# A change to a kernel

A Trainium2 kernel in raw Bass. Each change is traced through the code before it is run; then its result is given, and at the end why.

## The inputs

From the reference program:

~~~python
kernel_name = 'mk_xattn_ffn_d1_seqx_r2_80f759'
_drawn_inputs = setup_inputs
def setup_inputs(seed: int=0):
    np.random.seed(seed)
    _w = jnp.asarray
    def _rec_inputs():
        import jax
        import jax.numpy as jnp
        _rk = jax.random.key(seed)
        x = -0.000125 + 0.9999 * jax.random.normal(jax.random.fold_in(_rk, 1), (8, 100, 512), jnp.float32)
        _lenS = 100 - jax.random.randint(jax.random.fold_in(_rk, 7), (8,), 0, max(1, 100 // 4) + 1, jnp.int32)
        _lenS2 = 722 - jax.random.randint(jax.random.fold_in(_rk, 8), (8,), 0, max(1, 722 // 4) + 1, jnp.int32)
        _ctx_1024P = jax.random.normal(jax.random.fold_in(_rk, 11), (8, 16, 512), jnp.float32)
        _ctx_1024c = jax.random.dirichlet(jax.random.fold_in(_rk, 511), 0.3 * jnp.ones((16,), jnp.float32), (8, 722))
        _ctx_1024t = jnp.einsum('bsk,bkd->bsd', _ctx_1024c, _ctx_1024P)
        _ctx_1024t = _ctx_1024t * jax.lax.rsqrt(jnp.mean(jnp.square(_ctx_1024t)) + 1e-12) * 0.953939
        ctx_1024 = -1.78809e-06 + 0.0312453 * (_ctx_1024t + 0.3 * jax.random.normal(jax.random.fold_in(_rk, 611), (8, 722, 512), jnp.float32))
        return (x, ctx_1024)
    x, ctx_1024 = _rec_inputs()
    def _L0_xattn_setup():
        import jax, jax.numpy as jnp
        import numpy as np
        E, T, H, F = (16, 1024, 512, 2048)
        key = jax.random.key(seed)
        kx, k1, k2, k3 = jax.random.split(key, 4)
        s = 1.0 / np.sqrt(H)
        return {'x': jax.random.normal(kx, (E, T, H), dtype=jnp.float32), 'w1': jax.random.normal(k1, (E, F, H), dtype=jnp.float32) * s, 'v1': jax.random.normal(k2, (E, F, H), dtype=jnp.float32) * s, 'w2': jax.random.normal(k3, (E, F, H), dtype=jnp.float32) * s}
    _L0_xattn_all = _L0_xattn_setup()
    _L0_xattn_in = {k: v for k, v in _L0_xattn_all.items() if k in ()}
    del _L0_xattn_all
    def _L0_ffn_setup():
        import jax, jax.numpy as jnp
        import numpy as np
        B, S, D, F, E = (2, 1024, 512, 1024, 16)
        key = jax.random.key(seed)
        k = jax.random.split(key, 4)
        scale1 = float(np.sqrt(2.0 / D))
        scale2 = float(np.sqrt(2.0 / F))
        return {'h': jax.random.normal(k[0], (B, S, D), dtype=jnp.float32), 'router_w': jax.random.normal(k[1], (D, E), dtype=jnp.float32) * (1.0 / np.sqrt(D)), 'w1': jax.random.normal(k[2], (E, D, F), dtype=jnp.float32) * scale1, 'b1': jnp.zeros((E, F), dtype=jnp.float32), 'w2': jax.random.normal(k[3], (E, F, D), dtype=jnp.float32) * scale2, 'b2': jnp.zeros((E, D), dtype=jnp.float32)}
    _L0_ffn_all = _L0_ffn_setup()
    _L0_ffn_in = {k: v for k, v in _L0_ffn_all.items() if k in ('router_w', 'w1', 'b1', 'w2', 'b2')}
    del _L0_ffn_all
    return {'x': x, 'ctx_1024': ctx_1024, 'L0_ffn_router_w': _L0_ffn_in['router_w'], 'L0_ffn_w1': _L0_ffn_in['w1'], 'L0_ffn_b1': _L0_ffn_in['b1'], 'L0_ffn_w2': _L0_ffn_in['w2'], 'L0_ffn_b2': _L0_ffn_in['b2']}
def setup_inputs(seed=0):
    import zlib
    import numpy as np
    out = dict(_drawn_inputs(seed))
    spreads = {'L0_ffn_b1': (0.0, 0.416), 'L0_ffn_b2': (0.0, 0.407)}
    factors = {}
    for name, (base, spread) in spreads.items():
        noise = np.random.default_rng([zlib.crc32(name.encode()), seed]).standard_normal(out[name].shape)
        drawn = base * np.exp(spread * noise) if base else spread * noise
        out[name] = jnp.asarray(drawn.astype(out[name].dtype))
    for name, factor in factors.items():
        out[name] = (out[name] * factor).astype(out[name].dtype)
    return out
~~~

## The kernel

This version passes the check below. Parts that the changes do not touch are left out, as marked.

~~~python
# ... lines 1 to 4 stand in the diff
F32 = mybir.dt.float32
I32 = mybir.dt.int32
U32 = mybir.dt.uint32
ALU = mybir.AluOpType
ACT = mybir.ActivationFunctionType
AX = mybir.AxisListType
P = 128
NB, T, D, S = 8, 100, 512, 722
E, F = 16, 1024
TOK = NB * T
KD = D // P
KF = F // P
SC = -(-S // P)
CW = [min(P, S - P * c) for c in range(SC)]
# ... lines 19 to 27 stand in the diff
C_ID, C_ONE = 0, P
C_TRI = C_ONE + P
C_EM = C_TRI + T
# ... lines 31 to 55 left out
def build(nc, x, ctx_main, ctx_rest, router, w1, b1, w2, b2, consts, out):
    t_rows = nc.dram_tensor("t_rows", (TOK, D), F32).ap()
    xw_rows = nc.dram_tensor("xw_rows", (2 * TOK, XW), F32).ap()
    xw_by_token = xw_rows.rearrange("(n h) d -> n h d", h=2)
    out_halves = out.rearrange("b t (h d) -> (b t h) d", h=2)
    with ExitStack() as stack:
        def sb(name, shape, dt=F32):
            return stack.enter_context(nc.sbuf_tensor(name, shape, dt))
        def sem(name):
            return stack.enter_context(nc.semaphore(name))
        def sems(name, n):
            return [sem(f"{name}{i}") for i in range(n)]
        W1 = sb("W1", [P, SLOTS, KD, F])
        W2 = sb("W2", [P, SLOTS, KF, D])
# ... lines 70 to 83 stand in the diff
        bn_t, ag_t, ve_t, rs_t = sb("bn_t", [T, 6]), sb("ag_t", [T, 2]), sb("ve_t", [T, 1]), sb("rs_t", [T, 1])
        top, cand, who, gate = sb("top", [T, 1]), sb("cand", [T, E]), sb("who", [T, 1]), sb("gate", [T, 1])
        hot, hot_sum, hot_all = sb("hot", [T, E]), sb("hot_sum", [T, E]), sb("hot_all", [T, NB, E])
        rank_tmp, rank, over = sb("rank_tmp", [T, E]), sb("rank", [T, 1]), sb("over", [T, NTHR])
        quot, quot_all, rest = sb("quot", [T, 1]), sb("quot_all", [T, NB]), sb("rest", [T, 1])
        row_hot = sb("row_hot", [T, NB, BLK])
        cnt_over = ctxT[:, 0, 0:E * NTHR].rearrange("p (e n) -> p e n", e=E)
        before = ctxT[:, 1, 0:E * E].rearrange("p (e n) -> p e n", e=E)
        start_tok = ctxT[0:T, 2, 0:NB * E].rearrange("p (b e) -> p b e", b=NB)
        blk_hot = ctxT[0:T, 3, 0:NB * NCOL].rearrange("p (b n) -> p b n", b=NB)
# ... lines 94 to 113 stand in the diff
        thr = con[:, C_THR:C_THR + NTHR]
        rows64, blks = con[0:T, C_PM:C_PM + BLK], con[0:T, C_BLK:C_BLK + NCOL]
        tok_low = con[0:T, C_TOK:C_TOK + NB]
# ... lines 117 to 134 stand in the diff
            sem(n) for n in ("s_hid", "s_x2", "s_top", "s_cand", "s_who", "s_hot"))
        s_sum, s_rank, s_over, s_quot, s_rest, s_rowhot, s_gate = (
            sem(n) for n in ("s_sum", "s_rank", "s_over", "s_quot", "s_rest", "s_rowhot", "s_gate"))
        s_table, s_blkhot, s_ids, s_g0 = sem("s_table"), sem("s_blkhot"), sem("s_ids"), sem("s_g0")
        s_table2, s_yb_used, s_y_free = sem("s_table2"), sem("s_yb_used"), sem("s_y_free")
        s_apart_v, s_apart_p = sem("s_apart_v"), sem("s_apart_p")
        s_bps, s_hp, s_hTp, s_y = sem("s_bps"), sem("s_hp"), sem("s_hTp"), sem("s_y")
        s_w1_used, s_w2_used = sem("s_w1_used"), sem("s_w2_used")
        s_blkT, s_act = sem("s_blkT"), sem("s_act")
        s_hc, s_hb, s_yb, s_yo = sem("s_hc"), sem("s_hb"), sem("s_yb"), sem("s_yo")
        s_at_t, s_at_x, s_at_out = sem("s_at_t"), sem("s_at_x"), sem("s_at_out")
# ... lines 146 to 231 stand in the diff
                last.then_inc(signal, 1)
            def logits(b):
                pe.wait_ge(s_tT, b + 1)
# ... lines 235 to 293 stand in the diff
            pe.wait_ge(s_blkhot, 1)
            for h in range(2):
                for b in range(NB):
# ... lines 297 to 309 stand in the diff
                    for h in range(2):
                        last = nc.tensor.matmul(p_y[BLK * h:BLK * h + BLK, 0:HD], hT[:, 2 * (c % 4) + c // 4, :],
# ... lines 312 to 321 stand in the diff
                    for h in range(2):
                        last = nc.tensor.matmul(p_h[BLK * h:BLK * h + BLK, :], blkT[:, k, :],
                                                W1[:, slot, k, D * h:D * h + D],
                                                start=(k == 0), stop=(k == KD - 1))
                last.then_inc(s_hp, 1)
                transpose_block(j + 1, s_w1_used if first else None)
                if before_slot is not None:
                    second_layer(j - 1, before_slot)
                pe.wait_ge(s_hc, j + 1)
                for c in range(4):
                    last = nc.tensor.transpose(p_hT[:, P * c:P * c + P], h_pre[:, P * c:P * c + P], ident)
                    if c == 0 and first and before_slot is not None:
# ... lines 334 to 342 stand in the diff
            second_layer(last, (E - 1) % SLOTS)
        @block.scalar
# ... lines 345 to 379 stand in the diff
            gate_tanh(NB - 1)
            def copy_block(j):
                act.wait_ge(s_bps, j + 1)
                nc.scalar.copy(blkT[:, :, :], p_blk[:, :].rearrange("p (k t) -> p k t", k=KD)[:, :, 0:BLK]).then_inc(s_blkT, 1)
# ... lines 384 to 391 left out
        def _(dve):
            def apart():
                dve.sem_inc(s_apart_v, 1)
            def norm(b, src, bn, ag, ve, rs, s_bn, s_ag, s_ve, s_rs, dst, signal):
                nc.vector.bn_stats(bn[:, :], src).then_inc(s_bn, 1)
                dve.wait_ge(s_bn, b + 1)
                apart()
                nc.vector.bn_aggr(ag[:, :], bn[:, :]).then_inc(s_ag, 1)
                dve.wait_ge(s_ag, b + 1)
# ... lines 401 to 409 stand in the diff
                dve.wait_ge(s_top, b + 1)
                nc.vector.scalar_tensor_tensor(out=cand[:, :], in0=p_lg[0:T, 0:E], scalar=top[:, 0:1], in1=e_low,
                                               op0=ALU.is_ge, op1=ALU.mult).then_inc(s_cand, 1)
                dve.wait_ge(s_cand, b + 1)
                nc.vector.tensor_reduce(who[:, :], cand[:, :], AX.X, ALU.min).then_inc(s_who, 1)
                dve.wait_ge(s_who, b + 1)
# ... lines 416 to 422 stand in the diff
                nc.vector.tensor_tensor(hot_sum[:, :], hot_sum[:, :], hot[:, :], ALU.add).then_inc(s_sum, 1)
                dve.wait_ge(s_rank, b + 1)
                nc.vector.tensor_scalar(over[:, :], thr[0:T], rank[:, 0:1], None, ALU.is_le).then_inc(s_over, 1)
                dve.wait_ge(s_over, b + 1)
                nc.vector.tensor_reduce(quot[:, :], over[:, :], AX.X, ALU.add).then_inc(s_quot, 1)
                dve.wait_ge(s_quot, b + 1)
                nc.vector.scalar_tensor_tensor(out=rest[:, :], in0=quot[:, :], scalar=-float(BLK), in1=rank[:, :],
                                               op0=ALU.mult, op1=ALU.add).then_inc(s_rest, 1)
                nc.vector.tensor_scalar(quot_all[:, bass.ds(b, 1)], quot[:, :], 1.0, None, ALU.mult)
                dve.wait_ge(s_rest, b + 1)
# ... lines 433 to 469 stand in the diff
            dve.wait_ge(s_table2, 1)
            nc.vector.tensor_reduce(extra[:, :], cnt_over, AX.X, ALU.add).then_inc(s_table2, 1)
# ... lines 472 to 475 left out
            nc.vector.tensor_reduce(start[:, :], before, AX.X, ALU.add).then_inc(s_table2, 1)
            dve.wait_ge(s_table2, 4)
            nc.vector.tensor_tensor(start[:, :], start[:, :], e_num, ALU.add).then_inc(s_table2, 1)
            dve.wait_ge(s_table2, 5)
            dve.wait_ge(s_rowhot, 2 * NB)
            nc.vector.tensor_tensor(start_tok, hot_all[:, :, :], start[0:T, :].unsqueeze(1).to_broadcast([T, NB, E]),
                                    ALU.mult).then_inc(s_table2, 1)
# ... lines 483 to 487 left out
            nc.vector.tensor_reduce(blk_of[:, :], start_tok, AX.X, ALU.add).then_inc(s_table2, 1)
            dve.wait_ge(s_table2, 7)
            nc.vector.tensor_tensor(blk_of[:, :], blk_of[:, :], quot_all[:, :], ALU.add).then_inc(s_table2, 1)
# ... lines 491 to 498 left out
            nc.vector.tensor_scalar(id_tok[:, :], p_rk[:, 0:NCOL], float(TOK), None, ALU.add).then_inc(s_ids, 1)
            nc.vector.tensor_scalar(id_half[:, :], p_rk[:, 0:NCOL], 2.0, halves, ALU.mult, ALU.add).then_inc(s_ids, 1)
# ... lines 501 to 522 stand in the diff
            last = blocks_of_experts(dve, unit)
            finish(last, (E - 1) % SLOTS)
        @block.gpsimd
        def _(pool):
            def apart():
                pool.sem_inc(s_apart_p, 1)
# ... lines 529 to 598 stand in the diff
    def laid(a, shape, order):
        return np.ascontiguousarray(np.transpose(np.reshape(np.asarray(a), shape), order))
# ... lines 601 to 620 left out
~~~

## The check

Each version is built for the chip and then run in the instruction-level simulator with its race detector on. The run must end, and the outputs must be finite and agree with the reference within bounds. A version can fail by a data race, a semaphore race, a deadlock, NaN or inf, wrong values, a read of memory that it has not written, or a refusal by the build. The simulator fills memory that was never written with NaN and refuses most reads of bytes that still belong to an earlier tile.

## Change 1, to the kernel above

~~~diff
--- before.py
+++ after.py
@@ -1,4 +1,5 @@
 from contextlib import ExitStack
+from itertools import chain
 import numpy as np
 import concourse.bass as bass
 from concourse import mybir
@@ -19,9 +20,10 @@
 SA = 3 * P
 BLK = 64
 MAXB = E - 1 + -(-(TOK - E + 1) // BLK)
-NCOL = MAXB + 1
+NCOL = MAXB + 2
 NTHR = TOK // BLK
-SLOTS = 4
+SLOTS = 3
+RING = 3
 HD = D // 2
 XW = HD + 1
 EPS = 1e-5
@@ -70,14 +72,14 @@
         con = sb("con", [P, C_ALL])
         rw = sb("rw", [P, KD, E])
         b1s = sb("b1s", [P, E, KF])
-        xin = sb("xin", [T, 2, D])
-        work = sb("work", [P, 2 * SC * D])
+        xin = sb("xin", [T, RING, D])
+        work = sb("work", [P, RING * SC * D])
         ctxT = sb("ctxT", [P, KD, S])
         xn = sb("xn", [T, D])
         xnT = sb("xnT", [P, KD, T])
         hid = sb("hid", [T, S])
         hidT = sb("hidT", [P, SC, T])
-        xw = sb("xw", [T, 2, 2, XW])
+        xw = sb("xw", [T, RING, 2, XW])
         tn = sb("tn", [T, D])
         tT = sb("tT", [P, KD, T])
         bn_x, ag_x, ve_x, rs_x = sb("bn_x", [T, 6]), sb("ag_x", [T, 2]), sb("ve_x", [T, 1]), sb("rs_x", [T, 1])
@@ -94,20 +96,22 @@
         extra, start, blk_of = sb("extra", [P, E]), sb("start", [P, E]), sb("blk_of", [T, NB])
         ends = sb("ends", [P, E + 1], I32)
         id_tok, id_half = sb("id_tok", [P, NCOL], U32), sb("id_half", [P, NCOL], U32)
-        at_t, at_x, at_out = sb("at_t", [P, 1], U32), sb("at_x", [P, 1], U32), sb("at_out", [P, 1], U32)
-        cxs = [work[:, SC * D * i:SC * D * (i + 1)].rearrange("p (c d) -> p c d", c=SC) for i in range(2)]
+        at_t, at_x, at_out = ([sb(f"{n}{i}", [P, 1], U32) for i in range(2)] for n in ("at_t", "at_x", "at_out"))
+        cxs = [work[:, SC * D * i:SC * D * (i + 1)].rearrange("p (c d) -> p c d", c=SC) for i in range(RING)]
         used = [0]
         def part2(n):
             used[0] += n
-            assert used[0] <= 2 * SC * D
+            assert used[0] <= RING * SC * D
             return work[:, used[0] - n:used[0]]
-        g_t = part2(D)
-        g_x = part2(XW)
+        g_t = [part2(D) for _ in range(2)]
+        g_x2 = part2(2 * XW)
+        g_x = [g_x2[:, XW * i:XW * i + XW] for i in range(2)]
         blkT = part2(KD * BLK).rearrange("p (k t) -> p k t", k=KD)
         h_pre = part2(D)
         hT = part2(KF * BLK).rearrange("p (c t) -> p c t", c=KF)
         y_b = part2(HD)
-        y_out = part2(HD)
+        y_out2 = part2(2 * HD)
+        y_out = [y_out2[:, HD * i:HD * i + HD] for i in range(2)]
         b2s = part2(SLOTS * HD).rearrange("p (s d) -> p s d", s=SLOTS)
         ident, ones = con[:, C_ID:C_ID + P], con[:, C_ONE:C_ONE + P]
         tri, e_low = con[0:T, C_TRI:C_TRI + T], con[0:T, C_EM:C_EM + E]
@@ -117,18 +121,20 @@
         e_before = con[:, C_LT:C_LT + E * E].rearrange("p (e n) -> p e n", e=E)
         e_num, halves, neg_half = con[:, C_E:C_E + E], con[:, C_HALF:C_HALF + 1], con[0:T, C_NH:C_NH + 1]
         bank = [stack.enter_context(nc.psum_tensor(f"bank{i}", [P, 512], F32)) for i in range(8)]
-        p_xa, p_xb, p_t, p_att, p_lg, p_rk = bank[0], bank[1], bank[2], bank[5], bank[6], bank[7]
-        p_c = bank[3:5]
+        p_xa, p_xb, p_t, p_att, p_lg = bank[0], bank[1], bank[2], bank[6], bank[7]
+        p_rk = p_lg[:, 64:128]
+        p_c = bank[3:6]
         p_h, p_hT, p_blk, p_y = bank[0], bank[1], bank[2], bank[5]
         s_con, s_out0 = sem("s_con"), sem("s_out0")
-        s_x, s_ctx = sems("s_x", 2), sems("s_ctx", 2)
+        s_x, s_ctx = sems("s_x_in", RING), sems("s_ctx", RING)
         s_w1, s_w2, s_b2 = sems("s_w1", SLOTS), sems("s_w2", SLOTS), sems("s_b2", SLOTS)
-        s_trow, s_xwrow = sem("s_trow"), sems("s_xwrow", 2)
+        s_trow, s_xwrow = sem("s_trow"), sems("s_xwrow", RING)
         s_x1ps, s_tps, s_cps, s_lgps = sem("s_x1ps"), sem("s_tps"), sem("s_cps"), sem("s_lgps")
         s_hps, s_xnps, s_att, s_rkps = sem("s_hps"), sem("s_xnps"), sem("s_att"), sem("s_rkps")
         s_cntps, s_idps = sem("s_cntps"), sem("s_idps")
-        s_gelu, s_tT, s_ctxT, s_hidT = sem("s_gelu"), sem("s_tT"), sem("s_ctxT"), sem("s_hidT")
+        s_gelu, s_tT, s_ctxA, s_hidT = sem("s_gelu"), sem("s_tT"), sem("s_ctxA"), sem("s_hidT")
         s_tanh, s_xnT = sem("s_tanh"), sem("s_xnT")
+        s_ctxD = sem("s_ctxD")
         s_bnx, s_agx, s_vex, s_rsx, s_xn = (sem(n) for n in ("s_bnx", "s_agx", "s_vex", "s_rsx", "s_xn"))
         s_bnt, s_agt, s_vet, s_rst, s_t = (sem(n) for n in ("s_bnt", "s_agt", "s_vet", "s_rst", "s_t"))
         s_hid, s_x2, s_top, s_cand, s_who, s_hot = (
@@ -146,86 +152,90 @@
         s_gt, s_gx, s_done = sem("s_gt"), sem("s_gx"), sem("s_done")
         block = stack.enter_context(nc.Block())
         def batches(eng, step):
-            step(0, 0, True, False)
-            with eng.Fori(0, (NB - 2) // 2) as i:
-                for u in range(2):
-                    step(2 * i + (1 + u), (1 + u) % 2, False, False)
-            step(NB - 1, (NB - 1) % 2, False, True)
+            step(0, 0, 0, True, False)
+            with eng.Fori(0, (NB - 2) // RING) as i:
+                for u in range(RING):
+                    step(RING * i + (1 + u), i + (1 + u) // RING, (1 + u) % RING, False, False)
+            step(NB - 1, (NB - 1) // RING, (NB - 1) % RING, False, True)
         def last_block(eng):
             return eng.value_load(ends[0:1, E:E + 1], min_val=E - 1, max_val=MAXB - 1)
         def blocks_of_experts(eng, unit):
-            def rest_of(e, slot, first, end):
+            def rest_of(e, rnd, slot, first, end):
                 with eng.If(end > first + 1):
                     with eng.Fori(first + 1, end) as j:
-                        unit(j, e, slot, slot, False)
-            def expert(e, slot):
+                        unit(j, e, rnd, slot, slot, False)
+            def expert(e, rnd, slot):
                 first = eng.value_load(ends[0:1, bass.ds(e - 1, 1)], min_val=1, max_val=MAXB - 1)
                 end = eng.value_load(ends[0:1, bass.ds(e, 1)], min_val=2, max_val=MAXB)
-                unit(first, e, slot, (slot - 1) % SLOTS, True)
-                rest_of(e, slot, first, end)
+                unit(first, e, rnd, slot, (slot - 1) % SLOTS, True)
+                rest_of(e, rnd, slot, first, end)
             end = eng.value_load(ends[0:1, 0:1], min_val=1, max_val=MAXB - E + 1)
-            unit(0, 0, 0, None, True)
-            rest_of(0, 0, 0, end)
+            unit(0, 0, 0, 0, None, True)
+            rest_of(0, 0, 0, 0, end)
             with eng.Fori(0, (E - 1) // SLOTS) as g:
                 for s in range(SLOTS):
-                    expert(SLOTS * g + (1 + s), (1 + s) % SLOTS)
-            for e in range(1 + SLOTS * ((E - 1) // SLOTS), E):
-                expert(e, e % SLOTS)
+                    expert(SLOTS * g + (1 + s), g + (1 + s) // SLOTS, (1 + s) % SLOTS)
+            assert (E - 1) % SLOTS == 0
             return last_block(eng)
         @block.sync
         def _(sp):
             def load_batch(b):
-                sp.dma_start(xin[:, b % 2, :], x[b]).then_inc(s_x[b % 2], 16)
-                sp.dma_start(cxs[b % 2][:, 0:SC - 1, :], ctx_main[b]).then_inc(s_ctx[b % 2], 16)
-                sp.dma_start(cxs[b % 2][0:CW[-1], SC - 1, :], ctx_rest[b]).then_inc(s_ctx[b % 2], 16)
+                r = b % RING
+                sp.dma_start(xin[:, r, :], x[b]).then_inc(s_x[r], 16)
+                sp.dma_start(cxs[r][:, 0:SC - 1, :], ctx_main[b]).then_inc(s_ctx[r], 16)
+                sp.dma_start(cxs[r][0:CW[-1], SC - 1, :], ctx_rest[b]).then_inc(s_ctx[r], 16)
+            def load_half(dst, src, signal):
+                n = dst.shape[1] // 2
+                for h in range(2):
+                    sp.dma_start(dst[:, n * h:n * h + n], src[:, n * h:n * h + n]).then_inc(signal, 16)
             load_batch(0)
             sp.dma_start(con[:, :], consts).then_inc(s_con, 16)
             sp.dma_start(rw[:, :, :], router).then_inc(s_con, 16)
             sp.dma_start(b1s[:, :, :], b1).then_inc(s_con, 16)
             load_batch(1)
+            load_batch(2)
             for b in range(NB):
-                if b % 2 == 0:
-                    sp.dma_start(W1[:, b // 2], w1[b // 2]).then_inc(s_w1[b // 2], 16)
-                else:
-                    sp.dma_start(W2[:, b // 2], w2[b // 2]).then_inc(s_w2[b // 2], 16)
-                if b + 2 < NB:
+                if b // 2 < SLOTS:
+                    W, w, signal = (W1, w1, s_w1) if b % 2 == 0 else (W2, w2, s_w2)
+                    load_half(W[:, b // 2], w[b // 2], signal[b // 2])
+                sp.wait_ge(s_t, b + 1)
+                sp.dma_start(t_rows[T * b:T * b + T, :], tn[:, :]).then_inc(s_trow, 16)
+                if b + RING < NB:
                     sp.wait_ge(s_att, b + 1)
                     sp.wait_ge(s_x2, b + 1)
-                    load_batch(b + 2)
-                sp.wait_ge(s_t, b + 1)
-                sp.dma_start(t_rows[T * b:T * b + T, :], tn[:, :]).then_inc(s_trow, 16)
+                    load_batch(b + RING)
                 sp.wait_ge(s_gate, b + 1)
-                sp.dma_start(xw_by_token[T * b:T * b + T], xw[:, b % 2]).then_inc(s_xwrow[b % 2], 16)
+                sp.dma_start(xw_by_token[T * b:T * b + T], xw[:, b % RING]).then_inc(s_xwrow[b % RING], 16)
             sp.wait_ge(s_att, NB)
             for s in range(SLOTS):
                 for h in range(2):
                     sp.dma_start(b2s[BLK * h:BLK * h + BLK, s], b2[s, h].partition_broadcast(BLK)
                                  ).then_inc(s_b2[s], 16)
+            def load_expert(e, rnd, s):
+                one = bass.ds(e, 1)
+                sp.wait_ge(s_w1_used, e - 1)
+                load_half(W1[:, s], w1[one].rearrange("o p k f -> (o p) k f"), s_w1[s])
+                sp.wait_ge(s_w2_used, e - 2)
+                sp.wait_ge(s_w1[s], 32 * rnd + 16)
+                load_half(W2[:, s], w2[one].rearrange("o p k f -> (o p) k f"), s_w2[s])
+                sp.wait_ge(s_yb_used, e - 2)
+                for h in range(2):
+                    sp.dma_start(b2s[BLK * h:BLK * h + BLK, s], b2[one, h].partition_broadcast(BLK)
+                                 ).then_inc(s_b2[s], 16)
             with sp.Fori(1, E // SLOTS) as g:
                 for s in range(SLOTS):
-                    e = SLOTS * g + s
-                    sp.wait_ge(s_w1_used, e - 2)
-                    sp.dma_start(W1[:, s], w1[bass.ds(e, 1)].rearrange("o p k f -> (o p) k f")
-                                 ).then_inc(s_w1[s], 16)
-                    sp.wait_ge(s_w2_used, e - 3)
-                    sp.dma_start(W2[:, s], w2[bass.ds(e, 1)].rearrange("o p k f -> (o p) k f")
-                                 ).then_inc(s_w2[s], 16)
-                    sp.wait_ge(s_yb_used, e - 3)
-                    for h in range(2):
-                        sp.dma_start(b2s[BLK * h:BLK * h + BLK, s],
-                                     b2[bass.ds(e, 1), h].partition_broadcast(BLK)
-                                     ).then_inc(s_b2[s], 16)
+                    load_expert(SLOTS * g + s, g, s)
+            load_expert(E - 1, E // SLOTS, 0)
         @block.tensor
         def _(pe):
-            def transpose_context(b, par, groups):
-                for c in groups:
-                    if not (isinstance(b, int) and b == 0 and c < 2):
-                        pe.wait_ge(s_ctxT, 6 * b + (c - 1))
-                    for k in range(KD):
-                        last = nc.tensor.transpose(p_c[c % 2][:, P * k:P * k + CW[c]],
-                                                   cxs[par][0:CW[c], c, P * k:P * k + P],
-                                                   ident[0:CW[c], 0:CW[c]])
-                    last.then_inc(s_cps, 1)
+            def context_transposes(place, c):
+                for k in range(KD):
+                    last = nc.tensor.transpose(p_c[c % 3][:, P * k:P * k + CW[c]],
+                                               cxs[place][0:CW[c], c, P * k:P * k + P],
+                                               ident[0:CW[c], 0:CW[c]])
+                    if k == KD - 1:
+                        last.then_inc(s_cps, 1)
+                    yield
             def transpose_rows(src, signal):
                 for k in range(KD):
                     last = nc.tensor.transpose(p_t[:, T * k:T * k + T], src[:, P * k:P * k + P], ident[0:T, 0:T])
@@ -235,59 +245,91 @@
                 for k in range(KD):
                     last = nc.tensor.matmul(p_lg[0:T, 0:E], tT[:, k, :], rw[:, k, :],
                                             start=(k == 0), stop=(k == KD - 1))
-                last.then_inc(s_lgps, 1)
+                    if k == KD - 1:
+                        last.then_inc(s_lgps, 1)
+                    yield
             def ranks(b):
                 pe.wait_ge(s_hot, b + 1)
                 pe.wait_ge(s_sum, b + 1)
                 nc.tensor.matmul(p_rk[0:T, 0:E], tri, hot[:, :], start=True, stop=False)
                 nc.tensor.matmul(p_rk[0:T, 0:E], ones[0:T, 0:T], hot_sum[:, :],
                                  start=False, stop=True).then_inc(s_rkps, 1)
-            def step(b, par, first, last_batch):
-                nxt = (par + 1) % 2
-                pe.wait_ge(s_ctxT, 6 * b + 6)
+                yield
+            def run(*work):
+                for w in work:
+                    for _ in w:
+                        pass
+            def step(b, rnd, place, first, last_batch):
+                nxt = (place + 1) % RING
+                pe.wait_ge(s_ctxD, b + 1)
+                pe.wait_ge(s_ctxA, 5 * b + 5)
                 pe.wait_ge(s_xnT, b + 1)
                 if not first:
                     pe.wait_ge(s_hidT, b)
-                for dst, lo, hi in ((p_xa, 0, SA), (p_xb, SA, S)):
+                if not last_batch:
+                    pe.wait_ge(s_ctx[nxt], 32 * (rnd + (place + 1) // RING) + 32)
+                    small = chain(*(context_transposes(nxt, c) for c in range(3)))
+                else:
+                    small = iter(())
+                for i, (dst, lo, hi) in enumerate(((p_xa, 0, SA), (p_xb, SA, S))):
                     for k in range(KD):
                         last = nc.tensor.matmul(dst[0:T, 0:hi - lo], xnT[:, k, :], ctxT[:, k, lo:hi],
                                                 start=(k == 0), stop=(k == KD - 1))
-                last.then_inc(s_x1ps, 1)
+                        if i == 1 and k == KD - 1:
+                            last.then_inc(s_x1ps, 1)
+                        next(small, None)
+                        if k % 2:
+                            next(small, None)
+                run(small)
                 if not first:
                     pe.wait_ge(s_t, b)
                     transpose_rows(tn, s_tps)
                 if not last_batch:
-                    pe.wait_ge(s_ctx[nxt], 16 * b + (48 - 16 * nxt))
-                    transpose_context(b + 1, nxt, range(0, SC // 2))
-                if not first:
-                    logits(b - 1)
+                    pe.wait_ge(s_ctxD, b + 2)
+                    run(context_transposes(nxt, 3))
                 pe.wait_ge(s_hid, b + 1)
                 for c in range(SC):
                     last = nc.tensor.transpose((p_xa if c < 3 else p_xb)[0:CW[c], T * (c % 3):T * (c % 3) + T],
                                                hid[:, P * c:P * c + CW[c]], ident[0:T, 0:T])
                 last.then_inc(s_hps, 1)
                 if not last_batch:
-                    transpose_context(b + 1, nxt, range(SC // 2, SC))
-                if not first:
-                    ranks(b - 1)
-                if not last_batch:
+                    pe.wait_ge(s_ctxA, 5 * b + 6)
+                    run(context_transposes(nxt, 4))
                     pe.wait_ge(s_xn, b + 2)
                     transpose_rows(xn, s_xnps)
                 pe.wait_ge(s_hidT, b + 1)
+                if not last_batch:
+                    pe.wait_ge(s_ctxA, 5 * b + 7)
+                early = [iter(()) if first else logits(b - 1), iter(()) if last_batch else context_transposes(nxt, 5)]
                 for c in range(SC):
-                    last = nc.tensor.matmul(p_att[0:T, :], hidT[0:CW[c], c, :], cxs[par][0:CW[c], c, :],
+                    last = nc.tensor.matmul(p_att[0:T, :], hidT[0:CW[c], c, :], cxs[place][0:CW[c], c, :],
                                             start=(c == 0), stop=(c == SC - 1))
-                last.then_inc(s_att, 1)
+                    if c == SC - 1:
+                        last.then_inc(s_att, 1)
+                    if c < 2:
+                        next(early[0], None)
+                        next(early[0], None)
+                    elif c < 4:
+                        next(early[1], None)
+                        next(early[1], None)
+                    elif c == 4 and not first:
+                        run(early[0], ranks(b - 1))
+                run(*early)
             pe.wait_ge(s_con, 48)
             pe.wait_ge(s_ctx[0], 32)
-            transpose_context(0, 0, range(SC))
+            for c in range(SC):
+                if c == 3:
+                    pe.wait_ge(s_ctxD, 1)
+                if c > 3:
+                    pe.wait_ge(s_ctxA, c - 3)
+                run(context_transposes(0, c))
             pe.wait_ge(s_xn, 1)
             transpose_rows(xn, s_xnps)
             batches(pe, step)
             pe.wait_ge(s_t, NB)
             transpose_rows(tn, s_tps)
-            logits(NB - 1)
-            ranks(NB - 1)
+            run(logits(NB - 1))
+            run(ranks(NB - 1))
             pe.wait_ge(s_sum, NB + 1)
             nc.tensor.matmul(p_lg[:, 0:E], ones[0:T, :], hot_sum[:, :], start=True, stop=True
                              ).then_inc(s_cntps, 1)
@@ -297,13 +339,21 @@
                     last = nc.tensor.matmul(p_rk[BLK * h:BLK * h + BLK, 0:NCOL], row_hot[:, b, :], blk_hot[:, b, :],
                                             start=(b == 0), stop=(b == NB - 1))
             last.then_inc(s_idps, 1)
-            def transpose_block(j, used_sem=None):
-                pe.wait_ge(s_gt, 16 * j + 16)
+            def transpose_from(buf, used_sem):
                 for k in range(KD):
-                    last = nc.tensor.transpose(p_blk[:, P * k:P * k + P], g_t[:, P * k:P * k + P], ident)
+                    last = nc.tensor.transpose(p_blk[:, P * k:P * k + P], buf[:, P * k:P * k + P], ident)
                     if k == 0 and used_sem is not None:
                         last.then_inc(used_sem, 1)
                 last.then_inc(s_bps, 1)
+            def transpose_block(j, used_sem=None):
+                pe.wait_ge(s_gt, 16 * j + 16)
+                if isinstance(j, int):
+                    transpose_from(g_t[j % 2], used_sem)
+                else:
+                    with pe.If(pe.snap(j % 2) > 0):
+                        transpose_from(g_t[1], used_sem)
+                    with pe.Else():
+                        transpose_from(g_t[0], used_sem)
             def second_layer(j, slot):
                 pe.wait_ge(s_act, j + 1)
                 for c in range(KF):
@@ -312,10 +362,10 @@
                                                 W2[:, slot, c, HD * h:HD * h + HD],
                                                 start=(c == 0), stop=(c == KF - 1))
                 last.then_inc(s_y, 1)
-            def unit(j, e, slot, before_slot, first):
+            def unit(j, e, rnd, slot, before_slot, first):
                 pe.wait_ge(s_blkT, j + 1)
                 if first:
-                    pe.wait_ge(s_w1[slot], loads(e, slot))
+                    pe.wait_ge(s_w1[slot], 32 * rnd + 32)
                 if before_slot is not None:
                     pe.wait_ge(s_hc, j)
                 for k in range(KD):
@@ -334,9 +384,7 @@
                         last.then_inc(s_w2_used, 1)
                 last.then_inc(s_hTp, 1)
                 if first:
-                    pe.wait_ge(s_w2[slot], loads(e, slot))
-            def loads(e, slot):
-                return 4 * e + (16 - 4 * slot)
+                    pe.wait_ge(s_w2[slot], 32 * rnd + 32)
             pe.wait_ge(s_table, 1)
             transpose_block(0)
             last = blocks_of_experts(pe, unit)
@@ -345,35 +393,37 @@
         def _(act):
             def copy_context(b, groups):
                 for c in groups:
-                    act.wait_ge(s_cps, 6 * b + (c + 1))
+                    act.wait_ge(s_cps, SC * b + (c + 1))
                     nc.scalar.copy(ctxT[:, :, P * c:P * c + CW[c]],
-                                   p_c[c % 2][:, :].rearrange("p (k f) -> p k f", k=KD)[:, :, 0:CW[c]]
-                                   ).then_inc(s_ctxT, 1)
+                                   p_c[c % 3][:, :].rearrange("p (k f) -> p k f", k=KD)[:, :, 0:CW[c]]
+                                   ).then_inc(s_ctxA, 1)
             def copy_rows(dst, wait, signal, b):
                 act.wait_ge(wait, b + 1)
                 nc.scalar.copy(dst[:, :, :], p_t[:, 0:KD * T].rearrange("p (k t) -> p k t", k=KD)).then_inc(signal, 1)
             def gate_tanh(b):
                 act.wait_ge(s_top, b + 1)
                 nc.scalar.activation(gate[:, :], top[:, :], ACT.Tanh, scale=0.5).then_inc(s_tanh, 1)
-            def step(b, par, first, last_batch):
+            def step(b, rnd, place, first, last_batch):
                 act.wait_ge(s_x1ps, b + 1)
-                nc.scalar.activation(hid[:, 0:SA], p_xa[0:T, 0:SA], ACT.Gelu_apprx_tanh)
+                nc.scalar.activation(hid[:, 0:SA], p_xa[0:T, 0:SA], ACT.Gelu_apprx_tanh).then_inc(s_gelu, 1)
                 nc.scalar.activation(hid[:, SA:S], p_xb[0:T, 0:S - SA], ACT.Gelu_apprx_tanh).then_inc(s_gelu, 1)
+                if not last_batch:
+                    copy_context(b + 1, (1, 2))
                 if not first:
                     copy_rows(tT, s_tps, s_tT, b - 1)
                 if not last_batch:
-                    copy_context(b + 1, range(0, SC // 2))
+                    copy_context(b + 1, (3,))
                 act.wait_ge(s_hps, b + 1)
                 nc.scalar.copy(hidT[:, 0:3, :], p_xa[:, 0:3 * T].rearrange("p (c t) -> p c t", c=3))
                 nc.scalar.copy(hidT[:, 3:5, :], p_xb[:, 0:2 * T].rearrange("p (c t) -> p c t", c=2))
                 nc.scalar.copy(hidT[0:CW[5], 5, :], p_xb[0:CW[5], 2 * T:3 * T]).then_inc(s_hidT, 1)
                 if not last_batch:
-                    copy_context(b + 1, range(SC // 2, SC))
+                    copy_context(b + 1, (4,))
+                    copy_rows(xnT, s_xnps, s_xnT, b + 1)
+                    copy_context(b + 1, (5,))
                 if not first:
                     gate_tanh(b - 1)
-                if not last_batch:
-                    copy_rows(xnT, s_xnps, s_xnT, b + 1)
-            copy_context(0, range(SC))
+            copy_context(0, range(1, SC))
             copy_rows(xnT, s_xnps, s_xnT, 0)
             batches(act, step)
             copy_rows(tT, s_tps, s_tT, NB - 1)
@@ -401,9 +451,9 @@
                 nc.vector.tensor_scalar(ve[:, :], ag[:, 1:2], EPS, None, ALU.add).then_inc(s_ve, 1)
                 dve.wait_ge(s_rs, b + 1)
                 nc.vector.tensor_scalar(dst, src, ag[:, 0:1], rs[:, 0:1], ALU.subtract, ALU.mult).then_inc(signal, 1)
-            def norm_x(b, par, loads):
-                dve.wait_ge(s_x[par], loads)
-                norm(b, xin[:, par, :], bn_x, ag_x, ve_x, rs_x, s_bnx, s_agx, s_vex, s_rsx, xn[:, :], s_xn)
+            def norm_x(b, rnd, place):
+                dve.wait_ge(s_x[place], 16 * rnd + 16)
+                norm(b, xin[:, place, :], bn_x, ag_x, ve_x, rs_x, s_bnx, s_agx, s_vex, s_rsx, xn[:, :], s_xn)
             def route(b):
                 dve.wait_ge(s_lgps, b + 1)
                 nc.vector.tensor_reduce(top[:, :], p_lg[0:T, 0:E], AX.X, ALU.max).then_inc(s_top, 1)
@@ -416,7 +466,7 @@
                 nc.vector.tensor_scalar(hot[:, :], e_low, who[:, 0:1], None, ALU.is_equal).then_inc(s_hot, 1)
                 here = hot_all[:, bass.ds(b, 1), :].rearrange("p o e -> p (o e)")
                 nc.vector.tensor_scalar(here, e_low, who[:, 0:1], None, ALU.is_equal).then_inc(s_rowhot, 1)
-            def place(b, par):
+            def rank_and_gate(b, place):
                 dve.wait_ge(s_rkps, b + 1)
                 nc.vector.tensor_tensor_reduce(rank_tmp[:, :], p_rk[0:T, 0:E], hot[:, :], 1.0, 0.0,
                                                ALU.mult, ALU.add, rank[:, :]).then_inc(s_rank, 1)
@@ -433,37 +483,41 @@
                 here = row_hot[:, bass.ds(b, 1), :].rearrange("p o n -> p (o n)")
                 nc.vector.tensor_scalar(here, rows64, rest[:, 0:1], None, ALU.is_equal).then_inc(s_rowhot, 1)
                 dve.wait_ge(s_tanh, b + 1)
-                nc.vector.tensor_scalar(xw[:, par, 0, HD:XW], gate[:, :], 0.5, 0.5, ALU.mult, ALU.add)
-                nc.vector.tensor_scalar(xw[:, par, 1, HD:XW], gate[:, :], 0.5, 0.5, ALU.mult, ALU.add
+                nc.vector.tensor_scalar(xw[:, place, 0, HD:XW], gate[:, :], 0.5, 0.5, ALU.mult, ALU.add)
+                nc.vector.tensor_scalar(xw[:, place, 1, HD:XW], gate[:, :], 0.5, 0.5, ALU.mult, ALU.add
                                         ).then_inc(s_gate, 1)
-            def step(b, par, first, last_batch):
-                nxt = (par + 1) % 2
-                dve.wait_ge(s_gelu, b + 1)
+            def copy_context(b):
+                dve.wait_ge(s_cps, SC * b + 1)
+                nc.vector.tensor_copy(ctxT[:, :, 0:P], p_c[0][:, :].rearrange("p (k f) -> p k f", k=KD)
+                                      ).then_inc(s_ctxD, 1)
+            def step(b, rnd, place, first, last_batch):
+                if not last_batch:
+                    norm_x(b + 1, rnd + (place + 1) // RING, (place + 1) % RING)
+                    dve.wait_ge(s_x1ps, b + 1)
+                    copy_context(b + 1)
+                dve.wait_ge(s_gelu, 2 * b + 1)
                 nc.vector.tensor_tensor(hid[:, 0:SA], hid[:, 0:SA], p_xa[0:T, 0:SA], ALU.mult)
+                dve.wait_ge(s_gelu, 2 * b + 2)
                 nc.vector.tensor_tensor(hid[:, SA:S], hid[:, SA:S], p_xb[0:T, 0:S - SA], ALU.mult).then_inc(s_hid, 1)
                 if not first:
                     route(b - 1)
-                if not last_batch:
-                    norm_x(b + 1, nxt, pair_loads(b + 1, nxt))
-                if not first:
-                    place(b - 1, nxt)
+                    rank_and_gate(b - 1, (place - 1) % RING)
                 dve.wait_ge(s_att, b + 1)
-                dve.wait_ge(s_xwrow[par], pair_loads(b, par))
-                x2 = xw[:, par, :, 0:HD]
-                nc.vector.tensor_tensor(x2, xin[:, par, :].rearrange("p (h d) -> p h d", h=2),
+                dve.wait_ge(s_xwrow[place], 16 * rnd + 16)
+                x2 = xw[:, place, :, 0:HD]
+                nc.vector.tensor_tensor(x2, xin[:, place, :].rearrange("p (h d) -> p h d", h=2),
                                         p_att[0:T, :].rearrange("p (h d) -> p h d", h=2), ALU.add).then_inc(s_x2, 1)
                 dve.wait_ge(s_x2, b + 1)
                 dve.wait_ge(s_trow, 16 * b + 16)
                 norm(b, x2, bn_t, ag_t, ve_t, rs_t, s_bnt, s_agt, s_vet, s_rst,
                      tn[:, :].rearrange("p (h d) -> p h d", h=2), s_t)
-            def pair_loads(b, par):
-                return 8 * b + (16 - 8 * par)
             nc.vector.memset(hot_sum[:, :], 0.0).then_inc(s_sum, 1)
             dve.wait_ge(s_con, 48)
-            norm_x(0, 0, 16)
+            norm_x(0, 0, 0)
+            copy_context(0)
             batches(dve, step)
             route(NB - 1)
-            place(NB - 1, (NB - 1) % 2)
+            rank_and_gate(NB - 1, (NB - 1) % RING)
             dve.wait_ge(s_cntps, 1)
             nc.vector.tensor_tensor(cnt_over, p_lg[:, 0:E].unsqueeze(2).to_broadcast([P, E, NTHR]),
                                     thr.unsqueeze(1).to_broadcast([P, E, NTHR]), ALU.is_gt).then_inc(s_table2, 1)
@@ -501,22 +555,26 @@
             def finish(j, slot):
                 dve.wait_ge(s_y, j + 1)
                 nc.vector.tensor_tensor(y_b, p_y[:, 0:HD], b2s[:, slot], ALU.add).then_inc(s_yb, 1)
-                dve.wait_ge(s_yb, j + 1)
+                odd = dve.snap(j % 2) if not isinstance(j, int) else j % 2
+                xg = g_x2[:, bass.ds(odd * XW, HD)]
+                gates = g_x2[:, bass.ds(odd * XW + HD, 1)]
+                yo = y_out2[:, bass.ds(odd * HD, HD)]
                 dve.wait_ge(s_gx, 16 * j + 16)
                 dve.wait_ge(s_y_free, j + 1)
-                nc.vector.scalar_tensor_tensor(out=y_out, in0=y_b, scalar=g_x[:, HD:XW], in1=g_x[:, 0:HD],
+                dve.wait_ge(s_yb, j + 1)
+                nc.vector.scalar_tensor_tensor(out=yo, in0=y_b, scalar=gates, in1=xg,
                                                op0=ALU.mult, op1=ALU.add).then_inc(s_yo, 1)
-            def unit(j, e, slot, before_slot, first):
+            def unit(j, e, rnd, slot, before_slot, first):
                 dve.wait_ge(s_hp, j + 1)
                 nc.vector.tensor_copy(h_pre, p_h[:, :]).then_inc(s_hc, 1)
                 if before_slot is not None:
                     finish(j - 1, before_slot)
                     if first:
                         dve.sem_inc(s_yb_used, 1)
+                bias = b1s[:, bass.ds(e, 1), :].rearrange("p o c -> p (o c)").unsqueeze(2).to_broadcast([P, KF, BLK])
                 if first:
-                    dve.wait_ge(s_b2[slot], 8 * e + (32 - 8 * slot))
+                    dve.wait_ge(s_b2[slot], 32 * rnd + 32)
                 dve.wait_ge(s_hTp, j + 1)
-                bias = b1s[:, bass.ds(e, 1), :].rearrange("p o c -> p (o c)").unsqueeze(2).to_broadcast([P, KF, BLK])
                 nc.vector.tensor_tensor(hT[:, :, :], p_hT[:, :].rearrange("p (c t) -> p c t", c=KF), bias, ALU.add
                                         ).then_inc(s_hb, 1)
             dve.wait_ge(s_table, 1)
@@ -529,70 +587,83 @@
             def inverse_root(b, ve, rs, s_ve, s_rs):
                 pool.wait_ge(s_ve, b + 1)
                 nc.gpsimd.tensor_tensor(rs[:, :], ve[:, :], neg_half, ALU.pow).then_inc(s_rs, 1)
-            def step(b, par, first, last_batch):
+            def step(b, rnd, place, first, last_batch):
                 if not last_batch:
                     inverse_root(b + 1, ve_x, rs_x, s_vex, s_rsx)
                 inverse_root(b, ve_t, rs_t, s_vet, s_rst)
             pool.sem_inc(s_trow, 16)
-            pool.sem_inc(s_xwrow[0], 16)
-            pool.sem_inc(s_xwrow[1], 16)
+            for r in range(RING):
+                pool.sem_inc(s_xwrow[r], 16)
             bound_t, bound_x = pool.to_reg(TOK - 1), pool.to_reg(2 * TOK - 1)
             pool.wait_ge(s_con, 48)
             inverse_root(0, ve_x, rs_x, s_vex, s_rsx)
             batches(pool, step)
-            def gather_t(j, column):
-                nc.gpsimd.tensor_copy(at_t[:, :], id_tok[:, column]).then_inc(s_at_t, 1)
+            def column(j):
+                return slice(j, j + 1) if isinstance(j, int) else bass.ds(j, 1)
+            def gather_t(j, par):
+                nc.gpsimd.tensor_copy(at_t[par][:, :], id_tok[:, column(j)]).then_inc(s_at_t, 1)
                 pool.wait_ge(s_at_t, j + 1)
                 apart()
-                nc.gpsimd.indirect_dma_start(g_t[0:BLK], None, t_rows, bass.IndirectOffsetOnAxis(ap=at_t[0:BLK, :], axis=0),
+                nc.gpsimd.indirect_dma_start(g_t[par][0:BLK], None, t_rows,
+                                             bass.IndirectOffsetOnAxis(ap=at_t[par][0:BLK, :], axis=0),
                                              bounds_check=bound_t, oob_is_err=False).then_inc(s_gt, 16)
-            def gather_x(j, column):
-                nc.gpsimd.tensor_copy(at_x[:, :], id_half[:, column]).then_inc(s_at_x, 1)
+            def gather_x(j, par):
+                nc.gpsimd.tensor_copy(at_x[par][:, :], id_half[:, column(j)]).then_inc(s_at_x, 1)
                 pool.wait_ge(s_at_x, j + 1)
                 apart()
-                nc.gpsimd.indirect_dma_start(g_x, None, xw_rows, bass.IndirectOffsetOnAxis(ap=at_x[:, :], axis=0),
+                nc.gpsimd.indirect_dma_start(g_x[par], None, xw_rows,
+                                             bass.IndirectOffsetOnAxis(ap=at_x[par][:, :], axis=0),
                                              bounds_check=bound_x, oob_is_err=False).then_inc(s_gx, 16)
-            def scatter(j, column):
-                nc.gpsimd.tensor_copy(at_out[:, :], id_half[:, column]).then_inc(s_at_out, 1)
+            def scatter(j, par):
+                nc.gpsimd.tensor_copy(at_out[par][:, :], id_half[:, column(j)]).then_inc(s_at_out, 1)
                 pool.wait_ge(s_at_out, j + 1)
                 pool.wait_ge(s_yo, j + 1)
                 apart()
-                nc.gpsimd.indirect_dma_start(out_halves, bass.IndirectOffsetOnAxis(ap=at_out[:, :], axis=0), y_out,
-                                             None, bounds_check=bound_x, oob_is_err=False).then_inc(s_done, 16)
+                nc.gpsimd.indirect_dma_start(out_halves, bass.IndirectOffsetOnAxis(ap=at_out[par][:, :], axis=0),
+                                             y_out[par], None, bounds_check=bound_x, oob_is_err=False
+                                             ).then_inc(s_done, 16)
             pool.wait_ge(s_idps, 1)
-            nc.gpsimd.memset(g_t, 0.0).then_inc(s_g0, 1)
-            nc.gpsimd.memset(g_x, 0.0).then_inc(s_g0, 1)
+            for g in (*g_t, g_x2):
+                nc.gpsimd.memset(g, 0.0).then_inc(s_g0, 1)
             pool.wait_ge(s_trow, 16 * NB + 16)
-            for p in range(2):
-                pool.wait_ge(s_xwrow[p], 8 * NB + 16)
             pool.wait_ge(s_ids, 2)
-            pool.wait_ge(s_g0, 2)
+            pool.wait_ge(s_g0, 3)
+            gather_t(0, 0)
+            gather_t(1, 1)
+            for r in range(RING):
+                pool.wait_ge(s_xwrow[r], 16 * (1 + len(range(r, NB, RING))))
+            gather_x(0, 0)
             last = last_block(pool)
-            gather_t(0, slice(0, 1))
-            gather_x(0, slice(0, 1))
-            pool.wait_ge(s_gt, 16)
-            pool.wait_ge(s_bps, 1)
-            gather_t(1, slice(1, 2))
+            def block_step(j, par, scatters=True):
+                pool.wait_ge(s_bps, j + 1)
+                pool.wait_ge(s_gt, 16 * j + 32)
+                apart()
+                gather_t(j + 2, par)
+                if scatters:
+                    if not isinstance(j, int):
+                        pool.wait_ge(s_done, 16 * (j - 1))
+                    pool.sem_inc(s_y_free, 1)
+                    scatter(j - 1, 1 - par)
+                pool.wait_ge(s_gx, 16 * j + 16)
+                apart()
+                gather_x(j + 1, 1 - par)
             pool.sem_inc(s_y_free, 1)
-            def step2(j):
-                pool.wait_ge(s_bps, j + 1)
-                apart()
-                gather_t(j + 1, bass.ds(j + 1, 1))
-                if not isinstance(j, int):
-                    pool.wait_ge(s_done, 16 * (j - 1))
-                pool.sem_inc(s_y_free, 1)
-                scatter(j - 1, slice(0, 1) if isinstance(j, int) else bass.ds(j - 1, 1))
-                pool.wait_ge(s_gx, 16 * j)
-                apart()
-                gather_x(j, bass.ds(j, 1))
-            step2(1)
+            block_step(0, 0, scatters=False)
+            block_step(1, 1)
             with pool.Fori(2, last + 1) as j:
-                step2(j)
+                with pool.If(pool.snap(j % 2) > 0):
+                    block_step(j, 1)
+                with pool.Else():
+                    block_step(j, 0)
             pool.wait_ge(s_done, 16 * last)
-            pool.sem_inc(s_y_free, 1)
-            scatter(last, bass.ds(last, 1))
+            apart()
+            with pool.If(pool.snap(last % 2) > 0):
+                scatter(last, 1)
+            with pool.Else():
+                scatter(last, 0)
             pool.wait_ge(s_done, 16 * last + 16)
-            pool.wait_ge(s_gt, 16 * last + 32)
+            pool.wait_ge(s_gt, 16 * last + 48)
+            pool.wait_ge(s_gx, 16 * last + 32)
 def kernel(x, ctx_1024, L0_ffn_router_w, L0_ffn_w1, L0_ffn_b1, L0_ffn_w2, L0_ffn_b2):
     import concourse.bacc as bacc
     from concourse.bass_utils import run_bass_kernel_spmd
~~~

### Trace

1. The hunks, in order.
- Constants: `NCOL = MAXB + 2`, `SLOTS = 3`, `RING = 3`.
- SBUF: `xin`, `work`, `xw` get three places; `at_*`, `g_t`, `g_x`, `y_out` are doubled inside `work`.
- PSUM: `p_c` = banks 3 to 5, `p_att` = 6, `p_lg` = 7, and `p_rk` = columns 64:128 of bank 7.
- Semaphores: three-way `s_x`, `s_ctx`, `s_xwrow`; `s_ctxT` becomes `s_ctxA` and `s_ctxD`.
- Loops: `batches` and `blocks_of_experts` carry `rnd`.
- SP: weights load in halves, with three batches in flight.
- PE: context transposes are interleaved as generators; `transpose_block` chooses a buffer by parity.
- ACT: `s_gelu` twice per batch, and new places for the context copies.
- DVE: chunk 0 of the context is copied here, and `norm_x(b + 1)` moves to the head of `step`.
- Pool: `gather_t` goes two blocks ahead, and the buffers alternate.

2. Loop coverage. `batches` gives b = 0, then 3i+1+u for i = 0, 1 (1 to 6), then 7. Places are 0,1,2,0,1,2,0,1 and `rnd` is 0,0,0,1,1,1,2,2. Experts are 0, then 1 to 15 with g = 0..4; 15 % 3 = 0 satisfies the assert. The counts agree.

3. Space. One W1 slot is 4·1024·4 = 16 KiB per partition, and so is one W2 slot. Removing one of each frees 32 KiB. `work` grows by 12 KiB, `xin` by 2 KiB and `xw` by about 2 KiB, so the total falls. `part2` uses 1024+514+256+512+512+256+512+768 = 4354 elements of 9216. MAXB is 15+13 = 28, so NCOL is 30: `blk_hot` takes 240 of 722 columns and `p_rk` has 64. All fit. The layout of `consts` lies in omitted lines.

4. Context banks. Can chunk c of batch b+1 overwrite an uncopied bank? Chunk 0 follows chunk 3 of b (A count 5b+3) and chunks 1 and 2 follow 4 and 5; the step opens at `s_ctxA` ≥ 5b+5. Chunk 3 waits `s_ctxD` ≥ b+2, chunk 4 waits 5b+6, chunk 5 waits 5b+7. For b = 0 these are 2, 6, 7, exactly the copies of chunks 0, 1, 2 of batch 1. Twelve transposes are advanced by six `next` calls per pass of two. Copies into `ctxT` follow `s_x1ps`. Each reuse is closed.

5. Bank 7 shared by logits and ranks. Logits for b-1 are issued in step b after `pe.wait_ge(s_t, b)`, and `s_t` b follows DVE's `rank_and_gate(b - 2)`. Ranks wait `s_hot`, which DVE signals after `s_who`, hence after both reads of `p_lg`. Each group completes before the next starts, so cleared written-bits lose no partial sum. The final count matmul waits `s_sum` ≥ 9, signalled by an add queued behind the last read of `p_rk` on the same FIFO engine. No collision there.

6. The moved `norm_x`. Its last line writes `xn` and increments `s_xn`. There is one `xn` buffer, `[T, D]`, and PE reads it through `transpose_rows(xn, s_xnps)`. Before, `norm_x(b + 1)` came after `dve.wait_ge(s_gelu, b + 1)`, which implied that the x1 matmuls of batch b, and so `s_xnT` ≥ b+1, were done. Now it comes before every wait of the step. What protects the old rows?
Middle trip, b = 3: DVE finished step 2 with `dve.wait_ge(s_att, 3)`. PE transposed `xn` of batch 3 inside step 2, ahead of the matmul that raises `s_att` to 3. The write of batch 4's rows is ordered. For b = 6, `s_att` ≥ 6 from step 5 does the same; b = 7 does not call `norm_x`.

7. First trip, b = 0. The DVE stream is `norm_x(0, 0, 0)` giving `s_xn` = 1, `copy_context(0)` waiting `s_cps` ≥ 1, then `step(0, ...)` with `norm_x(1, 0, 1)`. The waits up to the write are `s_x[1]` ≥ 16, `s_bnx` ≥ 2, `s_agx` ≥ 2 and `s_rsx` ≥ 2. `s_x[1]` comes from a load that SP issues unconditionally. `s_rsx` comes from Pool, whose `inverse_root(1)` waits only on `s_vex` ≥ 2, raised by DVE.
The PE stream is chunks 0 to 5 with waits `s_ctxD` 1 and `s_ctxA` 1, 2, then `pe.wait_ge(s_xn, 1)`, then four transposes that read `xn`.
The only PE event DVE has seen is `s_cps` = 1, after chunk 0, before those transposes. No wait of DVE, Pool or SP on that path includes `s_xnps`, `s_xnT` or `s_x1ps`; `dve.wait_ge(s_x1ps, 1)` comes after the write. The Trainium skill's architecture page says that engines run in parallel and meet only through semaphores. So the write of batch 1's `xn` and PE's read of batch 0's are unordered. Nothing in the printed lines closes this.

8. Gathers. `gather_t(0, 0)` and `gather_t(1, 1)` are issued with only `s_at_t` between them, both on `s_gt`. PE takes `s_gt` ≥ 16 as block 0 ready. The skill's DMA page warns that two DMAs in flight on one semaphore can fill each other's count. The old code had `pool.wait_ge(s_gt, 16)` before the second. Later trips wait 16j+32 before gather j+2, so only this opening pair overlaps. This is a second exposure, semaphore-shaped, much later in the run.

9. Half loads. `load_expert` waits `s_w1[s]` ≥ 32·rnd+16 with both halves in flight, so either increment can meet it. PE still requires 32·rnd+32, so no data hangs on the intermediate value; a strict semaphore check could object.

10. Block buffers. `block_step(j)` waits `s_bps` ≥ j+1 before it refills `g_t[j % 2]`, and `scatter(j - 1)` follows `s_done` ≥ 16(j-1), so one scatter is in flight. `gather_x(j + 1)` comes after `scatter(j - 1)` has waited `s_yo` ≥ j, which closes the reuse of that half. The W1 refill for e waits `s_w1_used` ≥ e-1, above the e-2 needed for slot e-3. No cycle of waits shows.

11. Weighing. The `xn` pair of step 7 is unordered on every schedule and lies in the prologue, before any expert load or gather. The semaphore sharing of steps 8 and 9 comes later. The forecast is a data race on `xn`, between DVE's normalisation of batch 1 and PE's transposes of batch 0.

Verdict before the run: it fails with a data race (chance of passing: 6 in 100).

### Result

The version failed with a data race.

~~~text
RaceCondition: Single-core race (core 0)
WRITE(xn) without proper synchronization with prior op READ(xn) which is PE instruction #25, but this WRITE is only synchronized with PE instructions through #4.
Prior Instruction I-281 :  PE Matmult wait:S[s_xn]>=1 out=[dt.float32@bank2_set:[[512, 128], [1, 100]]] in=[dt.float32@con_set:[[760, 100], [1, 100]], dt.float32@xn_set:[[512, 100], [1, 128]]] start_tensor_calc=True stop_tensor_calc=True is_transpose=True tile_size=(128, 128) tile_position=(0, 0) 
Current Instruction I-1492 : DVE TensorScalarPtr wait:S[s_rsx]>=2 out=[dt.float32@xn_set:[[512, 100], [1, 512]]] in=[dt.float32@xin_set+512:[[1536, 100], [1, 512]], dt.float32@ag_x_set:[[2, 100], [1, 1]], dt.float32@rs_x_set:[[1, 100], [1, 1]]] op0=AluOpType.subtract reverse0=False op1=AluOpType.mult reverse1=False apply_transpose=False is_tensor_scalar_addr=False is_scalar_tensor_tensor=False is_tensor_tensor_scan=False negate_second_output=False  update:S[s_xn]++1
~~~

## Trying a fix

Steps 6 and 7: instruction #25 reads `xn`; DVE's I-1492 has followed PE only through #4. `s_xnps` supplies the order. The same slip leaves `p_t` without `s_tT` before the next `xn` transposes, the opening gathers without `s_gt`, and the half loads with one uncounted increment.

~~~diff
--- before.py
+++ after.py
@@ -217,5 +217,5 @@
                 load_half(W1[:, s], w1[one].rearrange("o p k f -> (o p) k f"), s_w1[s])
                 sp.wait_ge(s_w2_used, e - 2)
-                sp.wait_ge(s_w1[s], 32 * rnd + 16)
+                sp.wait_ge(s_w1[s], 32 * rnd + 32)
                 load_half(W2[:, s], w2[one].rearrange("o p k f -> (o p) k f"), s_w2[s])
                 sp.wait_ge(s_yb_used, e - 2)
@@ -296,4 +296,6 @@
                     pe.wait_ge(s_ctxA, 5 * b + 6)
                     run(context_transposes(nxt, 4))
+                    if not first:
+                        pe.wait_ge(s_tT, b)
                     pe.wait_ge(s_xn, b + 2)
                     transpose_rows(xn, s_xnps)
@@ -493,4 +495,5 @@
             def step(b, rnd, place, first, last_batch):
                 if not last_batch:
+                    dve.wait_ge(s_xnps, b + 1)
                     norm_x(b + 1, rnd + (place + 1) // RING, (place + 1) % RING)
                     dve.wait_ge(s_x1ps, b + 1)
@@ -630,4 +633,5 @@
             pool.wait_ge(s_g0, 3)
             gather_t(0, 0)
+            pool.wait_ge(s_gt, 16)
             gather_t(1, 1)
             for r in range(RING):
~~~

`s_xnps` reaches b+1 after the reads of `xn`, before DVE may replace it; PE needs nothing from the delayed write to get there. ACT raises `s_tT` to b from `s_tps`, which PE has already raised. The gather and load waits now count every increment in flight. No space changes and no cycle of waits appears. A fault in the block phase, hidden by the prologue's race, remains the main risk. Chance of passing: 77 in 100.

The patched version passed the check.

The pass confirms that the four waits together are enough; none was run alone, and the patched version was not run on a chip. The patch cures the fault. It gives up the overlap of the two opening gathers and of W2's load with W1's second half; a semaphore per `g_t` buffer could keep the first. "Count every increment in flight" is false: PE's `s_gt` wait for block j leaves out gather j+1, which is ordered after those counted.

## Why change 1 failed

The rule is in the Trainium skill's architecture page: engines meet only through semaphores, and unsynchronized access to the same memory is a real hazard. Before the change, `dve.wait_ge(s_gelu, b + 1)` protected `xn`: it implied the x1 matmuls of batch b, which PE issues behind the transposes of `xn`. A chip could transpose batch 1's rows as batch 0's; whether timing would show it is not run.

The trace in hindsight. The forecast was right, and steps 6 and 7 decided it. Step 1 is false in placing `at_*` inside `work`: they are separate `sb` tensors, while `g_t`, `g_x` and `y_out` are parts of `work`. Step 10 is false in "above the e-2 needed for slot e-3": `s_w1_used` reaches e-1 only in the first unit of expert e-2, which shows expert e-3 done, so e-1 is exactly what is needed.

The result leaves steps 8 and 9 open. The patched version mends both, but no run with only one of them present is shown. By the rule for a wait for at least a count, both were real semaphore races, though no data hung on the one of step 9: the increment left out was ordered neither after the wait nor after the increments counted.

The trace missed bank 2: `transpose_rows(xn, s_xnps)` could overwrite `p_t` before ACT copied it to `tT`, because `logits(b - 1)`, with its wait on `s_tT`, had moved behind those transposes. The added `pe.wait_ge(s_tT, b)` closes that; no run with only that wait missing is shown.

To carry over. When a producer of a single buffer is moved to the head of a pipelined step, check the first trip separately: the previous step's waits that order later trips are absent there. When a wait moves with its block, check which other buffer reuse it was also protecting.
